# QKV stage: initial loads issued inside the stage, the norm work split into two halves on TensorE and VectorE, and an early ScalarE activation

A Trainium2 kernel in raw Bass, reviewed for correctness before it was run.

## The reference

~~~python
import numpy as np
import jax
import jax.numpy as jnp
def _softmax(x, axis=-1):
    return jax.nn.softmax(x, axis=axis)
def _gelu(x):
    return jax.nn.gelu(x, approximate=True)
def _silu(x):
    return jax.nn.silu(x)
def _sigmoid(x):
    return jax.nn.sigmoid(x)
def _layernorm(x, axis=-1, eps=1e-05):
    m = jnp.mean(x, axis=axis, keepdims=True)
    v = jnp.var(x, axis=axis, keepdims=True)
    return (x - m) / jnp.sqrt(v + eps)
def _scatter_add(tgt, idx, src, axis=0):
    return tgt.at[idx].add(src)
def _segment_sum(src, seg, n):
    return jax.ops.segment_sum(src, seg, n)
kernel_name = 'mk_seq_preln_d1_jaxref_r4_021d00'
def setup_inputs(seed: int=0):
    np.random.seed(seed)
    _w = jnp.asarray
    def _L0_attn_setup():
        import jax, jax.numpy as jnp
        import numpy as np
        B, L, D, H = (2, 512, 256, 16)
        C = D // H
        SCALE = 1.0 / np.sqrt(D).astype(np.float32)
        key = jax.random.key(seed)
        ks = jax.random.split(key, 5)
        return {'x': jax.random.normal(ks[0], (B, L, D), dtype=jnp.float32), 'w_qkv': jax.random.normal(ks[1], (3 * D, D), dtype=jnp.float32) * (1.0 / np.sqrt(D)), 'b_qkv': jax.random.normal(ks[2], (3 * D,), dtype=jnp.float32) * 0.02, 'w_o': jax.random.normal(ks[3], (D, D), dtype=jnp.float32) * (1.0 / np.sqrt(D)), 'b_o': jax.random.normal(ks[4], (D,), dtype=jnp.float32) * 0.02}
    _L0_attn_in = _L0_attn_setup()
    def _L0_ffn_setup():
        import jax, jax.numpy as jnp
        import numpy as np
        E = 8
        G = 4
        LG = 2
        TOPK = 2
        ROUTE_SCALE = 1.0
        def _grouped_mm(x, w, counts):
            counts = counts.astype(jnp.int32)
            if hasattr(jax.lax, 'ragged_dot'):
                return jax.lax.ragged_dot(x, w, counts)
            offs = jnp.cumsum(counts)
            eid = jnp.searchsorted(offs, jnp.arange(x.shape[0]), side='right')
            oh = jax.nn.one_hot(eid, w.shape[0], dtype=x.dtype)
            return jnp.einsum('nd,ne,edh->nh', x, oh, w)
        key = jax.random.key(seed)
        ks = jax.random.split(key, 8)
        bs, slen, dim, hid, shid = (2, 512, 256, 128, 256)
        std = 0.02
        return {'x': jax.random.normal(ks[0], (bs, slen, dim), jnp.float32), 'w_gate': jax.random.normal(ks[1], (E, dim), jnp.float32) * std, 'w1': jax.random.normal(ks[2], (E, dim, hid), jnp.float32) * std, 'w2': jax.random.normal(ks[3], (E, hid, dim), jnp.float32) * std, 'w3': jax.random.normal(ks[4], (E, dim, hid), jnp.float32) * std, 'sw1': jax.random.normal(ks[5], (shid, dim), jnp.float32) * std, 'sw2': jax.random.normal(ks[6], (dim, shid), jnp.float32) * std, 'sw3': jax.random.normal(ks[7], (shid, dim), jnp.float32) * std, 'expert_bias': jnp.zeros((E,), jnp.float32)}
    _L0_ffn_in = _L0_ffn_setup()
    _d = {'L0_attn_x': _L0_attn_in['x'], 'L0_attn_w_qkv': _L0_attn_in['w_qkv'], 'L0_attn_b_qkv': _L0_attn_in['b_qkv'], 'L0_attn_w_o': _L0_attn_in['w_o'], 'L0_attn_b_o': _L0_attn_in['b_o'], 'L0_ffn_w_gate': _L0_ffn_in['w_gate'], 'L0_ffn_w1': _L0_ffn_in['w1'], 'L0_ffn_w2': _L0_ffn_in['w2'], 'L0_ffn_w3': _L0_ffn_in['w3'], 'L0_ffn_sw1': _L0_ffn_in['sw1'], 'L0_ffn_sw2': _L0_ffn_in['sw2'], 'L0_ffn_sw3': _L0_ffn_in['sw3'], 'L0_ffn_expert_bias': _L0_ffn_in['expert_bias']}
    _x0 = _d['L0_attn_x']
    _d['L0_attn_x'] = jax.random.normal(jax.random.fold_in(jax.random.key(seed), 1), (4, 2048, 256), dtype=_x0.dtype)
    del _x0
    return _d
def reference(L0_attn_x, L0_attn_w_qkv, L0_attn_b_qkv, L0_attn_w_o, L0_attn_b_o, L0_ffn_w_gate, L0_ffn_w1, L0_ffn_w2, L0_ffn_w3, L0_ffn_sw1, L0_ffn_sw2, L0_ffn_sw3, L0_ffn_expert_bias):
    def _L0_attn_ref(x, w_qkv, b_qkv, w_o, b_o):
        import jax, jax.numpy as jnp
        import numpy as np
        B, L, D, H = (2, 512, 256, 16)
        C = D // H
        SCALE = 1.0 / np.sqrt(D).astype(np.float32)
        b, l, d = x.shape
        h, c = (H, d // H)
        qkv = jnp.einsum('bld,ed->ble', x, w_qkv) + b_qkv
        q, k, v = jnp.split(qkv, 3, axis=-1)
        q = q.reshape(b, l, h, c)
        k = k.reshape(b, l, h, c)
        v = v.reshape(b, l, h, c)
        attn = jax.nn.softmax(jnp.einsum('blhc,bmhc->bhlm', q, k) * SCALE, axis=-1)
        heads = jnp.einsum('bhlm,bmhc->blhc', attn, v).reshape(b, l, d)
        return jnp.einsum('bld,ed->ble', heads, w_o) + b_o + x
    def _L0_ffn_ref(x, w_gate, w1, w2, w3, sw1, sw2, sw3, expert_bias):
        import jax, jax.numpy as jnp
        import numpy as np
        E = 8
        G = 4
        LG = 2
        TOPK = 2
        ROUTE_SCALE = 1.0
        def _grouped_mm(x, w, counts):
            counts = counts.astype(jnp.int32)
            if hasattr(jax.lax, 'ragged_dot'):
                return jax.lax.ragged_dot(x, w, counts)
            offs = jnp.cumsum(counts)
            eid = jnp.searchsorted(offs, jnp.arange(x.shape[0]), side='right')
            oh = jax.nn.one_hot(eid, w.shape[0], dtype=x.dtype)
            return jnp.einsum('nd,ne,edh->nh', x, oh, w)
        bs, slen, dim = x.shape
        xf = x.reshape(-1, dim)
        N = xf.shape[0]
        logits = xf @ w_gate.T
        scores = jax.nn.softmax(logits.astype(jnp.float32), axis=-1)
        original = scores
        s = (scores + expert_bias).reshape(N, G, E // G)
        group_scores = jax.lax.top_k(s, 2)[0].sum(-1)
        top_groups = jax.lax.top_k(group_scores, LG)[1]
        keep = jnp.zeros((N, G), bool).at[jnp.arange(N)[:, None], top_groups].set(True)
        masked = jnp.where(keep[:, :, None], s, -jnp.inf).reshape(N, E)
        topk_idx = jax.lax.top_k(masked, TOPK)[1]
        weights = (jnp.take_along_axis(original, topk_idx, axis=1) * ROUTE_SCALE).astype(x.dtype)
        counts = jnp.bincount(topk_idx.reshape(-1), length=E)
        flat_idx = topk_idx.reshape(-1)
        routed_in = xf[flat_idx]
        routed_in = (routed_in.astype(jnp.float32) * weights.reshape(-1, 1)).astype(x.dtype)
        h = jax.nn.silu(_grouped_mm(routed_in, w1, counts)) * _grouped_mm(routed_in, w3, counts)
        routed_out = _grouped_mm(h, w2, counts)
        shared = jax.nn.silu(xf @ sw1.T) * (xf @ sw3.T) @ sw2.T
        out = shared.at[flat_idx].add(routed_out)
        return out.reshape(bs, slen, dim)
    x = L0_attn_x
    x = x + _L0_attn_ref(_layernorm(x, axis=-1), L0_attn_w_qkv, L0_attn_b_qkv, L0_attn_w_o, L0_attn_b_o)
    x = x + _L0_ffn_ref(_layernorm(x, axis=-1), L0_ffn_w_gate, L0_ffn_w1, L0_ffn_w2, L0_ffn_w3, L0_ffn_sw1, L0_ffn_sw2, L0_ffn_sw3, L0_ffn_expert_bias)
    return x
_drawn_inputs = setup_inputs
def setup_inputs(seed=0):
    import zlib
    import numpy as np
    out = dict(_drawn_inputs(seed))
    spreads = {'L0_ffn_expert_bias': (0.0, 0.8)}
    factors = {'L0_attn_w_qkv': 2.683,
     'L0_attn_b_qkv': 4.768,
     'L0_attn_b_o': 5.817,
     'L0_ffn_w_gate': 8.0,
     'L0_ffn_w1': 6.951,
     'L0_ffn_w2': 6.058,
     'L0_ffn_w3': 6.819,
     'L0_ffn_sw1': 6.758,
     'L0_ffn_sw2': 6.71,
     'L0_ffn_sw3': 6.699}
    for name, (base, spread) in spreads.items():
        noise = np.random.default_rng([zlib.crc32(name.encode()), seed]).standard_normal(out[name].shape)
        drawn = base * np.exp(spread * noise) if base else spread * noise
        out[name] = jnp.asarray(drawn.astype(out[name].dtype))
    for name, factor in factors.items():
        out[name] = (out[name] * factor).astype(out[name].dtype)
    return out
~~~

## The kernel before

This version passed the check below.

Parts that the change does not touch are left out, as marked.

~~~python
from contextlib import ExitStack, nullcontext
import concourse.bass as bass
from concourse import mybir
F32, BF16, I32 = mybir.dt.float32, mybir.dt.bfloat16, mybir.dt.int32
ALU, ACT, AX = mybir.AluOpType, mybir.ActivationFunctionType, mybir.AxisListType
ds = bass.ds
B, L, D, H = 4, 2048, 256, 16
C = D // H
P = 128
TOK = B * L
TILES = TOK // P
GT = 4
GN = GT * P
GROUPS = TOK // GN
GPB = L // GN
DH = D // P
KT = L // P
HEADS = B * H
HPH = P // C
HID, NE, NG = 128, 8, 4
SCALE = 1.0 / D ** 0.5
EPS = 1e-5
Q_GROUPS = ((0, 3), (1, 2), (2, 1))
K_RUNS = ((0, 3), (0, 2), (0, 1))
SR = 6 * C
LEAST_SUM = 1e-26
NORM_UP = 1.02
# ... lines 28 to 37 left out
NPB = H * P // HEADS
# ... lines 39 to 60 left out
def qkv_stage(nc, sb, sem, ps, m):
    with ExitStack() as ctx:
        xln = sb(ctx, "xln", [P, 2, GT, D], F32)
        xT = sb(ctx, "xT", [P, 2, DH, GN], F32)
        r = sb(ctx, "r", [P, 4, GN], F32)
        r1 = sb(ctx, "r1", [P, 4, GN], F32)
        split = sb(ctx, "split", [P, 2, 4, 3, GN], BF16)
        sq = sb(ctx, "sq", [P, 4, GN], BF16)
        vst = sb(ctx, "vst", [P, 2, H, GT, C], F32)
        st6 = sb(ctx, "st6", [P, 2, GT, 6], F32)
        mv = sb(ctx, "mv", [P, 2, GT, 2], F32)
        veps = sb(ctx, "veps", [P, GT], F32)
        q2 = sb(ctx, "q2", [HPH, 2, 2, GN], F32)
        nmax = sb(ctx, "nmax", [HPH, 2, GROUPS], F32)
        kept, mark, cast = sem("a_kept"), sem("a_mark"), sem("a_cast")
        bn, aggr, veps_ready, rstd_ready, xln_ready = (sem("a_bn"), sem("a_aggr"), sem("a_veps_ready"), sem("a_rstd_ready"),
                                                       sem("a_xln_ready"))
        tr_done, xT_ready, qk_done, v_done, v_evac = (sem("a_tr_done"), sem("a_xT_ready"), sem("a_qk_done"), sem("a_v_done"),
                                                      sem("a_v_evac"))
        r_ready, r1_ready, mid_ready, split_ready = sem("a_r_ready"), sem("a_r1_ready"), sem("a_mid_ready"), sem("a_split_ready")
        stored = [sem("a_stored0"), sem("a_stored1")]
        sq_ready, nrm_done, nrm_red = sem("a_sq_ready"), sem("a_nrm_done"), sem("a_nrm_red")
        shift_ready, shift_stored = sem("a_shift_ready"), sem("a_shift_stored")
        tr = ps[:, 0:2, :]
        qkb = ps[:, 2:4, :]
        vb = ps[:, 4:6, :].rearrange("p a (t d) -> p a t d", t=2)
        nb = [ps[0:HPH, 6, :], ps[0:HPH, 7, :]]
        block = ctx.enter_context(nc.Block())
        @block.sync
        def _(sp):
            def load_x(b):
                for c in range(GPB):
                    sp.dma_start(m.x[:, ds((b * GPB + c) * GT, GT), :], m.xg[ds(b * GPB + c, 1)].rearrange("o p t d -> p (o t) d")).then_inc(m.x_ld, 16)
            def store_qk(b):
                for c in range(GPB):
                    for j in range(4):
                        wait_apart(sp, split_ready, b * (GPB * 4) + (c * 4 + j + 5), mark)
                        sp.dma_start(m.scr[j // 2][:, ds(b * D + (j % 2) * P, P), c * GN:(c + 1) * GN]
                                     .rearrange("s p n -> p s n"),
                                     split[:, c % 2, j, :, :]).then_inc(stored[c % 2], 16)
                    wait_apart(sp, v_evac, b * GPB + (c + 2), mark)
                    sp.dma_start(m.v_dram[:, ds(b * H, H), c * GT * C:(c + 1) * GT * C],
                                 vst[:, c % 2, :, :, :].rearrange("p h t c -> p h (t c)")).then_inc(stored[c % 2], 16)
                    wait_apart(sp, nrm_red, b * (4 * GPB) + (4 * c + 4), mark)
                    sp.dma_start(m.q2_dram[ds(b * H, H), c * GN:(c + 1) * GN].rearrange("(j h) n -> h j n", j=2),
                                 q2[:, c % 2, :, :]).then_inc(stored[c % 2], 16)
            with sp.Fori(0, B - 1) as b:
                wait_apart(sp, m.x_ld, b * (16 * GPB) + 16 * (GPB - 1), mark)
                load_x(b + 1)
                store_qk(b)
            for u in range(2):
                sp.wait_ge(stored[u], 96 * ((B - 1) * GPB // 2 + 1))
            sp.wait_ge(nrm_red, (B - 1) * GPB * 4 + 2)
            turn_norms(nc, sp, m, nmax, 0, B - 1)
            store_qk(B - 1)
            sp.wait_ge(shift_ready, 1)
            sp.dma_start(by_partition(m.shift_dram)[0:(B - 1) * NPB, :], m.shift_all[0:(B - 1) * NPB, :]).then_inc(shift_stored, 16)
            for u in range(2):
                sp.wait_ge(stored[u], 96 * (GROUPS // 2 + 1))
            sp.wait_ge(nrm_red, GROUPS * 4 + 2)
            turn_norms(nc, sp, m, nmax, B - 1, B)
            sp.wait_ge(shift_stored, 16)
            sp.wait_ge(m.late_ld, 16 * len(m.late_loads))
        @block.gpsimd
        def _(pool):
            def norm(g, c):
                wait_apart(pool, aggr, g + 1, mark)
                nc.gpsimd.tensor_scalar(veps[:, :], mv[:, c % 2, :, 1], EPS, None, ALU.add).then_inc(veps_ready, 1)
                pool.wait_ge(veps_ready, g + 1)
                nc.gpsimd.tensor_tensor(m.rstd1[:, ds(g * GT, GT)], veps[:, :], m.mhalf[:, 0:GT], ALU.pow).then_inc(rstd_ready, 1)
            def low_parts(g, c):
                for j in range(4):
                    pool.wait_ge(mid_ready, g * 4 + j + 1)
                    nc.gpsimd.tensor_tensor(split[:, c % 2, j, 2, :], r1[:, j, :], split[:, c % 2, j, 1, :],
                                            ALU.subtract).then_inc(split_ready, 1)
            norm(0, 0)
            norm(1, 1)
            def batch(b, last):
                for c in range(GPB):
                    g = b * GPB + c
                    low_parts(g, c)
                    if not (last and c >= GPB - 2):
                        norm(g + 2, (c + 2) % GPB)
            with pool.Fori(0, B - 1) as b:
                batch(b, False)
            batch(B - 1, True)
        @block.vector
        def _(dve):
            for count, free in ((r_ready, 4), (r1_ready, 4), (split_ready, 4), (xT_ready, 1), (v_done, 2), (v_evac, 1),
                                (nrm_done, 4), (nrm_red, 2), (tr_done, 2), (stored[0], 96), (stored[1], 96)):
                dve.sem_inc(count, free)
            def statistics(g, b, c):
                if c == 0 and b is not None:
                    wait_apart(dve, m.x_ld, b * (16 * GPB) + 16 * (GPB - 1), mark)
                for t in range(GT):
                    last = nc.vector.bn_stats(st6[:, c % 2, t, :], flat(m.x[:, ds(g * GT + t, 1), :]))
                last.then_inc(bn, 1)
                wait_apart(dve, bn, g + 1, mark)
                for t in range(GT):
                    last = nc.vector.bn_aggr(mv[:, c % 2, t, :], st6[:, c % 2, t, :])
                last.then_inc(aggr, 1)
                dve.wait_ge(aggr, g + 1)
                nc.vector.tensor_copy(m.stat1[:, ds(g * GT, GT), :], mv[:, c % 2, :, :]).then_inc(kept, 1)
            def normalise(g, c):
                dve.wait_ge(tr_done, g + 1)
                dve.wait_ge(rstd_ready, g + 1)
                for t in range(GT):
                    nc.vector.tensor_scalar(xln[:, c % 2, t, :], flat(m.x[:, ds(g * GT + t, 1), :]),
                                            mv[:, c % 2, t, 0:1], m.rstd1[:, ds(g * GT + t, 1)],
                                            ALU.subtract, ALU.mult).then_inc(xln_ready, 1)
            def parts(g, c, chunks):
                for j in chunks:
                    n = g * 4 + j
                    dve.wait_ge(r_ready, n + 5)
                    dve.wait_ge(split_ready, n + 1)
                    nc.vector.tensor_tensor(r1[:, j, :], r[:, j, :], split[:, c % 2, j, 0, :],
                                            ALU.subtract).then_inc(r1_ready, 1)
                    dve.wait_ge(nrm_done, n + 1)
                    nc.vector.tensor_tensor(sq[:, j, :], split[:, c % 2, j, 0, :], split[:, c % 2, j, 0, :],
                                            ALU.mult).then_inc(sq_ready, 1)
            def rest(g, b, c):
                dve.wait_ge(v_done, g + 3)
                dve.wait_ge(stored[c % 2], b * 192 + 96 * (c // 2 + 1))
                nc.vector.tensor_tensor(vst[:, c % 2, :, :, :], vb.rearrange("p a t (h c) -> p h (a t) c", c=C),
                                        bcast(m.bv[:, :].rearrange("p (h c) -> p h c", c=C), 2, GT), ALU.add).then_inc(v_evac, 1)
                for j in range(4):
                    dve.wait_ge(nrm_done, g * 4 + j + 5)
                    if j < 2:
                        nc.vector.tensor_scalar(q2[:, c % 2, j, :], nb[j % 2], NORM_UP, None, ALU.mult).then_inc(nrm_red, 1)
                    else:
                        nc.vector.reduce_max(nmax[:, j - 2, ds(g, 1)], nb[j % 2], AX.X).then_inc(nrm_red, 1)
            dve.wait_ge(m.x_first, 16)
            statistics(0, None, 0)
            normalise(0, 0)
            dve.wait_ge(m.w_ld, 16 * len(m.first_loads))
            nc.vector.tensor_copy(m.headsum[:, :], m.headsum_f[:, :])
            nc.vector.tensor_copy(m.identb[:, :], m.ident[:, :]).then_inc(cast, 1)
            dve.wait_ge(m.x_ld, 16 * (GPB - 1))
            statistics(1, 0, 1)
            def batch(b, last):
                for c in range(GPB):
                    g = b * GPB + c
                    parts(g, c, (0, 1))
                    if not (last and c == GPB - 1):
                        normalise(g + 1, (c + 1) % GPB)
                    parts(g, c, (2, 3))
                    rest(g, b, c)
                    if not (last and c >= GPB - 2):
                        statistics(g + 2, b + (c + 2) // GPB, (c + 2) % GPB)
                    if last and c == 1:
                        largest_norms(nc, dve, m, 0, B - 1)
            with dve.Fori(0, B - 1) as b:
                batch(b, False)
            batch(B - 1, True)
            dve.wait_ge(nrm_red, GROUPS * 4 + 2)
            dve.wait_ge(kept, GROUPS)
            dve.wait_ge(cast, 1)
        @block.scalar
        def _(act):
            def turned(g, c):
                act.wait_ge(tr_done, g + 3)
                act.wait_ge(v_done, g + 1)
                nc.scalar.copy(xT[:, c % 2, 0, :], tr[:, 0, :])
                nc.scalar.copy(xT[:, c % 2, 1, :], tr[:, 1, :]).then_inc(xT_ready, 1)
            def biased(g, b, c):
                act.wait_ge(stored[c % 2], b * 192 + 96 * (c // 2 + 1))
                def middle(j):
                    act.wait_ge(r1_ready, g * 4 + j + 5)
                    nc.scalar.copy(split[:, c % 2, j, 1, :], r1[:, j, :]).then_inc(mid_ready, 1)
                for j in range(4):
                    n = g * 4 + j
                    act.wait_ge(qk_done, n + 1)
                    act.wait_ge(r1_ready, n + 1)
                    nc.scalar.activation(split[:, c % 2, j, 0, :], qkb[:, j % 2, :], ACT.Identity, bias=m.bqk[:, j:j + 1])
                    nc.scalar.activation(r[:, j, :], qkb[:, j % 2, :], ACT.Identity, bias=m.bqk[:, j:j + 1]).then_inc(r_ready, 1)
                    if j > 0:
                        middle(j - 1)
                middle(3)
            act.wait_ge(m.w_ld, 16 * len(m.first_loads))
            turned(0, 0)
            def batch(b, last):
                for c in range(GPB):
                    g = b * GPB + c
                    biased(g, b, c)
                    if not (last and c == GPB - 1):
                        turned(g + 1, (c + 1) % GPB)
                    if last and c == 1:
                        root_norms(nc, act, m, 0, B - 1, shift_ready)
            with act.Fori(0, B - 1) as b:
                batch(b, False)
            batch(B - 1, True)
        @block.tensor
        def _(pe):
            pe.wait_ge(m.w_ld, 16 * len(m.first_loads))
            def turn(g, c):
                pe.wait_ge(xT_ready, g + 1)
                for t in range(GT):
                    pe.wait_ge(xln_ready, g * GT + t + 1)
                    for k in range(DH):
                        last = nc.tensor.transpose(tr[:, k, t * P:(t + 1) * P], xln[:, c % 2, t, k * P:(k + 1) * P], m.ident[:, :])
                last.then_inc(tr_done, 1)
            def qk(g, c):
                pe.wait_ge(xT_ready, g + 2)
                for j in range(4):
                    pe.wait_ge(r_ready, g * 4 + j + 3)
                    for k in range(DH):
                        last = nc.tensor.matmul(qkb[:, j % 2, :], m.wqkv[:, k, j * P:(j + 1) * P], xT[:, c % 2, k, :],
                                                start=(k == 0), stop=(k == DH - 1))
                    last.then_inc(qk_done, 1)
            def v(g, c):
                pe.wait_ge(v_evac, g + 1)
                for t in range(GT):
                    for k in range(DH):
                        last = nc.tensor.matmul(vb[:, t // 2, t % 2, :], xT[:, c % 2, k, t * P:(t + 1) * P],
                                                m.wqkv[:, k, 2 * D:3 * D], start=(k == 0), stop=(k == DH - 1))
                last.then_inc(v_done, 1)
            def norms(g):
                for j in range(4):
                    pe.wait_ge(sq_ready, g * 4 + j + 1)
                    pe.wait_ge(nrm_red, g * 4 + j + 1)
                    nc.tensor.matmul(nb[j % 2], m.headsum[:, :], sq[:, j, :], start=True, stop=True).then_inc(nrm_done, 1)
            turn(0, 0)
            pe.wait_ge(cast, 1)
            def batch(b, last):
                for c in range(GPB):
                    g = b * GPB + c
                    qk(g, c)
                    if not (last and c == GPB - 1):
                        turn(g + 1, (c + 1) % GPB)
                    v(g, c)
                    norms(g)
            with pe.Fori(0, B - 1) as b:
                batch(b, False)
            batch(B - 1, True)
def attention_stage(nc, sb_of, sem_of, ps, m, exact):
    run = "_exact" if exact else ""
    def sem(name):
        return sem_of(name + run)
    def sb(ctx, name, shape, dt):
        return sb_of(ctx, name + run, shape, dt)
    def when_needed(eng):
        if not exact:
            return nullcontext()
        return eng.If(eng.value_load(m.flag[0:1, 0:1], min_val=0, max_val=1) == 1)
    stack = SR + (2 if exact else 1)
    PS = 4
    STEPS = 4 * KT
    slot = [s % 3 for s in range(STEPS - 1)] + [1]
    back_to = [next(d for d in range(1, STEPS) if slot[(s - d) % STEPS] == slot[s]) for s in range(STEPS)]
    with ExitStack() as ctx:
        qs = [sb(ctx, f"qs{u}", [stack, L], BF16) for u in range(2)]
        ks = [sb(ctx, f"ks{u}", [stack, L], BF16) for u in range(2)]
        probs = sb(ctx, "probs", [P, PS, L], F32)
        vst = sb(ctx, "vst_b", [P, 2, KT * C], F32)
        vs = sb(ctx, "vs", [P, 2, KT, 2 * C], F32)
        osb = sb(ctx, "osb", [P, 512], F32)
        sums = sb(ctx, "sums", [P, 512], F32)
        rc = sb(ctx, "rc", [P, 512], F32)
        hout = sb(ctx, "hout", [P, 2, 512], F32)
        loaded = sb(ctx, "loaded", [P, 1], F32)
        rcmax = sb(ctx, "rcmax", [P, HEADS], F32)
        worst = sb(ctx, "worst", [P, 1], F32)
        verdict = sb(ctx, "verdict", [1, 2], F32)
        part = sb(ctx, "part", [P, KT, 4], F32)
        rowmax = sb(ctx, "rowmax", [P, KT], F32)
        shift = sb(ctx, "shift", [KT, 2, 2, P], BF16)
        setup, mark = sem("b_setup"), sem("b_mark")
        qk_ld = [sem("b_qk_ld0"), sem("b_qk_ld1")]
        sc_done, exp_done, pv_done, v_staged = sem("b_sc_done"), sem("b_exp_done"), sem("b_pv_done"), sem("b_v_staged")
        v_ld = [sem("b_v_ld0"), sem("b_v_ld1")]
        o_evac, sums_ready, rc_ready, hd_done = sem("b_o_evac"), sem("b_sums_ready"), sem("b_rc_ready"), sem("b_hd_done")
        hd_stored = [sem("b_hd_stored0"), sem("b_hd_stored1")]
        if exact:
            mx_done, mx_red, row_ready, rowT, shi, shift_ready = (
                sem("b_mx_done"), sem("b_mx_red"), sem("b_row_ready"), sem("b_rowT"), sem("b_shi"), sem("b_shift_ready"))
# ... lines 336 to 341 left out
        PAIRS = HEADS // 2
        LOADS = 6 if exact else 7
        block = ctx.enter_context(nc.Block())
        @block.sync
        def _(sp):
            def load(n, u):
                row = 0
                for s, times in Q_GROUPS:
                    src = m.scr[0][s, ds(n * C, C), :]
                    sp.dma_start(qs[u][row:row + times * C, :], bcast(src, 0, times) if times > 1 else src).then_inc(qk_ld[u], 16)
                    row += times * C
                row = 0
# ... lines 354 to 376 left out
            with when_needed(sp):
# ... lines 378 to 393 left out
                for u in range(2):
                    sp.wait_ge(hd_stored[u], 64 * (PAIRS + 1))
        @block.gpsimd
        def _(pool):
            def stage_v(i, u):
                wait_apart(pool, v_ld[u], i * 16 + 16, mark)
                nc.gpsimd.tensor_copy(vs[:, u, :, C:2 * C], vst[:, u, :].rearrange("p (t c) -> p t c", c=C)).then_inc(v_staged, 1)
            with when_needed(pool):
# ... lines 402 to 404 left out
                with pool.Fori(1, PAIRS) as i:
                    for u in range(2):
                        wait_apart(pool, pv_done, i * (2 * KT) + (u - 1) * KT + PS, mark)
                        stage_v(i, u)
        @block.vector
        def _(dve):
            def row_max(n, i, u):
# ... lines 412 to 458 left out
            if not exact:
# ... lines 460 to 467 left out
                dve.wait_ge(fin, 4)
        @block.scalar
        def _(act):
            with when_needed(act):
                if not exact:
                    root_norms(nc, act, m, B - 1, B, shift_ready)
                nc.scalar.activation(loaded[:, :], m.zeros[:, 0:1], ACT.Exp)
                with act.Fori(0, PAIRS) as i:
                    for s in range(STEPS):
# ... lines 477 to 480 left out
                        nc.scalar.activation(probs[:, s // 2 % PS, half * (L // 2):(half + 1) * (L // 2)], sc[slot[s]],
                                             ACT.Exp, scale=SCALE).then_inc(exp_done, 1)
        @block.tensor
        def _(pe):
            def max_scores(n, i, u):
# ... lines 486 to 496 left out
            def scores(i, s, first):
# ... lines 498 to 509 left out
                last.then_inc(sc_done, 1)
            def values(i, u, kt):
                n = 2 * i + u
                if kt == 0:
# ... lines 514 to 520 left out
            def pair(i, first, last):
                for t in range(2 * KT):
                    for s in (2 * t + 3, 2 * t + 4):
                        if not (last and s >= STEPS):
                            scores(i, s, first)
                    values(i, t // KT, t % KT)
            with when_needed(pe):
                pe.wait_ge(setup, 3)
# ... lines 529 to 537 left out
def dense_stage(nc, sb, sem, ps, m):
    with ExitStack() as ctx:
# ... lines 540 to 555 left out
        ab_done, th_ready, sg_ready, g_ready = sem("c_ab_done"), sem("c_th_ready"), sem("c_sg_ready"), sem("c_g_ready")
        so_done, y_ready, stored = sem("c_so_done"), sem("c_y_ready"), sem("c_stored")
        hT_ld = [hT_ld0, hT_ld1]
        half_ready, kept, mark = sem("c_half_ready"), sem("c_kept"), sem("c_mark")
# ... lines 560 to 563 left out
        ab = [ps[:, 4:6, :], ps[:, 6:8, :]]
        block = ctx.enter_context(nc.Block())
        @block.sync
        def _(sp):
            sp.sem_inc(stored, 32)
            def load_heads(b, c):
                sp.dma_start(hT[:, c % 2, :, :], m.heads_dram[ds(b * D, D), c * GN:(c + 1) * GN]
                             .rearrange("(k p) n -> p k n", p=P)).then_inc(hT_ld[c % 2], 16)
            def store_out(g, u):
                wait_apart(sp, y_ready, g + 2, mark)
                sp.dma_start(m.og[ds(g, 1)].rearrange("o p t d -> p (o t) d"), y[:, u, :, :]).then_inc(stored, 16)
                wait_apart(sp, stored, g * 16 + 48, mark)
            def batch(b, last):
                for c in range(GPB):
# ... lines 578 to 585 left out
            batch(B - 1, True)
        @block.gpsimd
        def _(pool):
            for count, free in ((pj_done, 1), (x1_ready, 1), (ftr_done, 1), (fT_ready, 1), (lg_evac, 1), (g_ready, 2),
                                (so_done, 1), (y_ready, 1)):
                pool.sem_inc(count, free)
            with pool.Fori(0, B) as b:
                for c in range(GPB):
# ... lines 594 to 599 left out
                    nc.gpsimd.tensor_tensor(m.rstd2[:, ds(g * GT, GT)], veps[:, :], m.mhalf[:, 0:GT], ALU.pow).then_inc(rstd_ready, 1)
        @block.scalar
        def _(act):
            def feed(g, u):
# ... lines 604 to 612 left out
            with act.Fori(0, GROUPS) as g:
                feed(g, None)
        @block.vector
        def _(dve):
            nc.vector.tensor_scalar(m.sw2h[:, :, :], m.sw2[:, :, :], 0.5, None, ALU.mult).then_inc(half_ready, 1)
# ... lines 618 to 653 left out
            def put_out(g, u):
                dve.wait_ge(so_done, g + 2)
                dve.wait_ge(stored, g * 16 + 16)
                nc.vector.tensor_tensor(y[:, u, :, :], m.x[:, ds(g * GT, GT), :], so, ALU.add).then_inc(y_ready, 1)
            def pair(i, first, last):
# ... lines 659 to 675 left out
            put_out(GROUPS - 1, 1)
        @block.tensor
        def _(pe):
            pe.wait_ge(half_ready, 1)
# ... lines 680 to 728 left out
def routed_stage(nc, sb, sem, ps, m):
    RT = 2 * TILES
    JE = NE * NE
    QT = 2
    STEPS = TILES // QT
    BIG = 3.0e38
    with ExitStack() as ctx:
# ... lines 736 to 740 left out
        ohb = big[:, RT * JE:RT * JE * 3 // 2].bitcast(BF16).rearrange("p (r j e) -> p r j e", j=NE, e=NE)
        rest = RT * JE * 3 // 2
        s8 = [big[:, rest + i * TILES * NE:rest + (i + 1) * TILES * NE].rearrange("p (t e) -> p t e", e=NE) for i in range(5)]
        one = [sb(ctx, f"one{i}", [P, TILES], F32) for i in range(3)]
        s4 = [sb(ctx, f"s4_{i}", [P, TILES, NG], F32) for i in range(5)]
        rest += 5 * TILES * NE
        ohk = big[:, rest:rest + RT * NE].rearrange("p (t k e) -> p t k e", k=2, e=NE)
        ohkw = sb(ctx, "ohkw", [P, TILES, 2, NE], F32)
        wk = sb(ctx, "wk", [P, TILES, 2], F32)
# ... lines 750 to 766 left out
        final = sb(ctx, "final", [NE, D], F32)
        w_ld, rows_ld, a_ld, out_st = sem("d_w_ld"), sem("d_rows_ld"), sem("d_a_ld"), sem("d_out_st")
        step, shifted, exped = sem("d_step"), sem("d_shifted"), sem("d_exped")
        cnt_ready, cnt_sum, x0_ready, x0_tr, x0T_ready, tabs_done, arow_ready, tabs_ready = (
# ... lines 771 to 783 left out
        ob = ps[0:NE, 2, 0:D]
        block = ctx.enter_context(nc.Block())
        @block.sync
        def _(sp):
            for dst, src in ((w1, m.w1_dram), (w3, m.w3_dram)):
                for k in range(DH):
                    sp.dma_start(dst[:, k, :, :], src[:, k * P:(k + 1) * P, :].rearrange("e p h -> p e h")).then_inc(w_ld, 16)
            sp.dma_start(w2[:, :, :], m.w2_dram.rearrange("e p d -> p e d")).then_inc(w_ld, 16)
            sp.dma_start(rows[:, :], m.out_rows).then_inc(rows_ld, 16)
            sp.wait_ge(arow_ready, 1)
# ... lines 794 to 797 left out
            sp.wait_ge(out_st, 16)
        @block.gpsimd
        def _(pool):
            nc.gpsimd.memset(ad[:, :, :], 0.0).then_inc(tabs_ready, 1)
            pool.wait_ge(ohw_ready, 1)
            quarter = RT // 4
            for i in range(4):
                s = slice(i * quarter, (i + 1) * quarter)
                nc.gpsimd.tensor_tensor(ohw[:, s, :, :], bcast(ohkw[:, :, :, :].rearrange("p t k e -> p (t k) e")[:, s, :], 3, NE),
                                        bcast(span[:, s, :], 2, NE), ALU.mult).then_inc(ohw_ready, 1)
        @block.scalar
        def _(act):
            act.wait_ge(shifted, 1)
# ... lines 811 to 825 left out
            for u in range(2):
                tanh(STEPS - 2 + u, u)
        @block.vector
        def _(dve):
            for count in (a_done, sil_ready, sum_done, z_ready, ohT_ready):
# ... lines 831 to 836 left out
            V = nc.vector
# ... lines 838 to 888 left out
            for i in range(4):
# ... lines 890 to 892 left out
                if i == 0:
                    dve.wait_ge(a_ld, 32)
                    dve.wait_ge(tabs_ready, 1)
                    for part in range(3):
                        src = a2 if part == 0 else arest
                        for u in range(2):
                            d = ad[u * JE:(u + 1) * JE, part, u * HID:(u + 1) * HID]
                            link(V.tensor_copy(d, src[u * JE:(u + 1) * JE, :]))
                            if part < 2:
                                link(V.tensor_tensor(arest[u * JE:(u + 1) * JE, :], src[u * JE:(u + 1) * JE, :], d, ALU.subtract))
                    V.memset(reached[:, 0:1, 0:1], 0.0).then_inc(tabs_ready, 1)
            def weigh(q, u):
# ... lines 905 to 925 left out
            V.tensor_tensor(final[:, :], rows[:, :], ob, ALU.add).then_inc(final_ready, 1)
        @block.tensor
        def _(pe):
            pe.wait_ge(x0_ready, 1)
# ... lines 930 to 932 left out
            pe.wait_ge(x0T_ready, 1)
            pe.wait_ge(w_ld, 16 * (2 * DH + 1))
            for a in range(2):
                for k in range(DH):
# ... lines 937 to 948 left out
            gflat = gb.rearrange("p j e -> p (j e)")
            nc.tensor.matmul(gflat, m.zeros[:, :], m.ones[:, 0:JE], start=True, stop=False)
            def turn(q, u):
                pe.wait_ge(ohT_ready, q + 1)
# ... lines 953 to 983 left out
            for q in range(STEPS - 3, STEPS):
                add_up(q, q % 2)
            nc.tensor.matmul(gflat, m.zeros[:, :], m.ones[:, 0:JE], start=False, stop=True).then_inc(g_done, 1)
            pe.wait_ge(h_ready, 1)
            for e in range(NE):
# ... lines 989 to 992 left out
def preln_attention_moe(nc, x, w_qkvT, b_qk, b_v, w_oT, b_o, w_gateT, w1, w2, w3, sw1T, sw2T, sw3T, expert_bias,
                        ident, headsum, iota, upto, rowno, out):
    m = Memory()
    with ExitStack() as outer:
        def sb(ctx, name, shape, dt):
            return ctx.enter_context(nc.sbuf_tensor(name, shape, dt))
        def sem(name):
            return outer.enter_context(nc.semaphore(name))
        outer_sb = lambda name, shape, dt: sb(outer, name, shape, dt)
        ps = outer.enter_context(nc.psum_tensor("ps", [P, 8, 512], F32))
# ... lines 1003 to 1015 left out
        m.bqk = outer_sb("bqk", [P, 4], F32)
        m.bv = outer_sb("bv", [P, D], F32)
        m.bo = outer_sb("bo", [P, D], F32)
        m.ebias = outer_sb("ebias", [P, NE], F32)
        m.ident = outer_sb("ident", [P, P], F32)
        m.identb = outer_sb("identb", [P, P], BF16)
        m.headsum_f = outer_sb("headsum_f", [P, HPH], F32)
        m.headsum = outer_sb("headsum", [P, HPH], BF16)
        m.ones = outer_sb("ones", [P, P], F32)
        m.zeros = outer_sb("zeros", [P, P], F32)
        m.mhalf = outer_sb("mhalf", [P, GT], F32)
        m.iota = outer_sb("iota", [P, NE], F32)
        m.upto = outer_sb("upto", [P, NE, NE], F32)
        m.rowno = outer_sb("rowno", [P, 2 * TILES], F32)
        m.flag = outer_sb("flag", [1, 1], I32)
        m.scr = [nc.dram_tensor(f"{n}_parts", [3, B * D, L], BF16, kind="Internal").ap() for n in ("q", "k")]
        m.q2_dram = nc.dram_tensor("q_norms_squared", [B * H, L], F32, kind="Internal").ap()
        m.k2_dram = nc.dram_tensor("k_norms_squared", [B * H, GPB], F32, kind="Internal").ap()
        m.shift_dram = nc.dram_tensor("bounds", [B * H, L], BF16, kind="Internal").ap()
        m.n_ld, m.k2_stored, m.k2_step = sem("n_ld"), sem("k2_stored"), sem("k2_step")
        m.v_dram = nc.dram_tensor("v", [P, B * H, KT * C], F32, kind="Internal").ap()
        m.heads_dram = nc.dram_tensor("heads", [B * D, L], F32, kind="Internal").ap()
        flat_x = x.rearrange("b l d -> (b l) d")
        flat_out = out.rearrange("b l d -> (b l) d")
        m.xg = flat_x.rearrange("(g t p) d -> g p t d", t=GT, p=P)
        m.og = flat_out.rearrange("(g t p) d -> g p t d", t=GT, p=P)
        m.out_rows = flat_out[0:NE, :]
        m.w1_dram, m.w2_dram, m.w3_dram = w1, w2, w3
        halves = lambda w: w.rearrange("(k p) n -> p k n", p=P)
        m.first_loads = [
            (m.ident[:, :], ident), (m.wqkv[:, :, :], halves(w_qkvT)), (m.headsum_f[:, :], headsum),
            (m.bqk[:, :], b_qk), (m.bv[:, :], b_v.partition_broadcast(P)),
        ]
        m.late_loads = [
            (m.bo[:, :], b_o.partition_broadcast(P)), (m.wo[:, :, :], halves(w_oT)), (m.wg[:, :, :], halves(w_gateT)),
            (m.sw1[:, :, :], halves(sw1T)), (m.sw2[:, :, :], halves(sw2T)), (m.sw3[:, :, :], halves(sw3T)),
            (m.ebias[:, :], expert_bias.partition_broadcast(P)), (m.iota[:, :], iota.partition_broadcast(P)),
            (m.upto[:, :, :], upto.partition_broadcast(P)), (m.rowno[:, :], rowno),
        ]
        m.flatwk = lambda wk, q: wk[:, :, :].rearrange("p t k -> p (t k)")[:, ds(q * 4, 4)]
        m.rowtile = lambda ohb, t: ohb.rearrange("p r j e -> p (r j e)")[:, ds(t * P, P)]
        m.rowhalf = lambda ohw, r: ohw.rearrange("p r j e -> p (r j e)")[:, ds(r * NE * NE, NE * NE)]
        m.x_first, m.x_ld, m.w_ld, m.late_ld = sem("x_first"), sem("x_ld"), sem("w_ld"), sem("late_ld")
        with nc.Block() as block:
            @block.sync
            def _(sp):
                sp.dma_start(m.x[:, 0:GT, :], m.xg[0]).then_inc(m.x_first, 16)
                for dst, src in m.first_loads:
                    sp.dma_start(dst, src).then_inc(m.w_ld, 16)
                for g in range(1, GPB):
                    sp.dma_start(m.x[:, g * GT:(g + 1) * GT, :], m.xg[g]).then_inc(m.x_ld, 16)
                for dst, src in m.late_loads:
                    sp.dma_start(dst, src).then_inc(m.late_ld, 16)
            @block.gpsimd
            def _(pool):
                nc.gpsimd.memset(m.mhalf[:, :], -0.5)
            @block.vector
            def _(dve):
                nc.vector.memset(m.ones[:, :], 1.0)
                nc.vector.memset(m.zeros[:, :], 0.0)
        with ExitStack() as ctx:
            m.q2_all = sb(ctx, "q2_all", [P, HEADS * L // P], F32)
            m.k2_all = sb(ctx, "k2_all", [P, GPB], F32)
            m.k2_max = sb(ctx, "k2_max", [P, 1], F32)
            m.shift_all = sb(ctx, "shift_all", [P, HEADS * L // P], BF16)
            qkv_stage(nc, sb, sem, ps, m)
            attention_stage(nc, sb, sem, ps, m, exact=False)
        attention_stage(nc, sb, sem, ps, m, exact=True)
        dense_stage(nc, sb, sem, ps, m)
        routed_stage(nc, sb, sem, ps, m)
def kernel(**inputs):
    import numpy as np
    import concourse.bacc as bacc
    from concourse.bass_utils import run_bass_kernel_spmd
    whole = {k: np.asarray(v) for k, v in inputs.items()}
    plain = lambda name: np.ascontiguousarray(whole[name])
    turned = lambda name: np.ascontiguousarray(whole[name].T)
    row = np.arange(P)[:, None] * 2 + np.arange(TILES * 2)[None, :] // 2 * (2 * P) + np.arange(TILES * 2)[None, :] % 2
    arrays = {
        "x": plain("L0_attn_x"), "w_qkvT": turned("L0_attn_w_qkv"),
        "b_qk": np.ascontiguousarray(whole["L0_attn_b_qkv"][:2 * D].reshape(4, P).T), "b_v": whole["L0_attn_b_qkv"][2 * D:],
        "w_oT": turned("L0_attn_w_o"), "b_o": plain("L0_attn_b_o"), "w_gateT": turned("L0_ffn_w_gate"),
        "w1": plain("L0_ffn_w1"), "w2": plain("L0_ffn_w2"), "w3": plain("L0_ffn_w3"),
        "sw1T": turned("L0_ffn_sw1"), "sw2T": turned("L0_ffn_sw2"), "sw3T": turned("L0_ffn_sw3"),
        "expert_bias": plain("L0_ffn_expert_bias"),
        "ident": np.eye(P, dtype=np.float32),
        "headsum": np.repeat(np.eye(HPH, dtype=np.float32), C, axis=0),
        "iota": np.arange(NE, dtype=np.float32),
        "upto": np.tril(np.ones((NE, NE), dtype=np.float32)),
        "rowno": row.astype(np.float32),
    }
    nc = bacc.Bacc("TRN2", target_bir_lowering=False, num_devices=1)
    args = [nc.dram_tensor(f"in_{n}", list(a.shape), mybir.dt.from_np(a.dtype), kind="ExternalInput").ap() for n, a in arrays.items()]
    out = nc.dram_tensor("out", [B, L, D], F32, kind="ExternalOutput").ap()
    preln_attention_moe(nc, *args, out)
    r = run_bass_kernel_spmd(nc, [{f"in_{n}": a for n, a in arrays.items()}], core_ids=[0])
    return r.results[0]["out"]
~~~

## The change

The change shortens the start of the kernel and smooths the first stage's pipeline. The input and weight DMAs move from the opening block into the QKV stage's sync program, so the engines no longer reach the first barrier behind the DMA issue. The four norm matmuls per group are split: the query pair runs right after the projections and the key pair after the value matmuls, with VectorE evacuating in the same order. A one-column activation on ScalarE is issued before the weight wait so that its start-up cost overlaps the loads.

~~~diff
--- before.py
+++ after.py
@@ -103,8 +103,15 @@
                                  vst[:, c % 2, :, :, :].rearrange("p h t c -> p h (t c)")).then_inc(stored[c % 2], 16)
                     wait_apart(sp, nrm_red, b * (4 * GPB) + (4 * c + 4), mark)
                     sp.dma_start(m.q2_dram[ds(b * H, H), c * GN:(c + 1) * GN].rearrange("(j h) n -> h j n", j=2),
                                  q2[:, c % 2, :, :]).then_inc(stored[c % 2], 16)
+            sp.dma_start(m.x[:, 0:GT, :], m.xg[0]).then_inc(m.x_first, 16)
+            for dst, src in m.first_loads:
+                sp.dma_start(dst, src).then_inc(m.w_ld, 16)
+            for g in range(1, GPB):
+                sp.dma_start(m.x[:, g * GT:(g + 1) * GT, :], m.xg[g]).then_inc(m.x_ld, 16)
+            for dst, src in m.late_loads:
+                sp.dma_start(dst, src).then_inc(m.late_ld, 16)
             with sp.Fori(0, B - 1) as b:
                 wait_apart(sp, m.x_ld, b * (16 * GPB) + 16 * (GPB - 1), mark)
                 load_x(b + 1)
                 store_qk(b)
@@ -177,16 +184,18 @@
                                             ALU.subtract).then_inc(r1_ready, 1)
                     dve.wait_ge(nrm_done, n + 1)
                     nc.vector.tensor_tensor(sq[:, j, :], split[:, c % 2, j, 0, :], split[:, c % 2, j, 0, :],
                                             ALU.mult).then_inc(sq_ready, 1)
-            def rest(g, b, c):
+            def values(g, b, c):
                 dve.wait_ge(v_done, g + 3)
                 dve.wait_ge(stored[c % 2], b * 192 + 96 * (c // 2 + 1))
                 nc.vector.tensor_tensor(vst[:, c % 2, :, :, :], vb.rearrange("p a t (h c) -> p h (a t) c", c=C),
                                         bcast(m.bv[:, :].rearrange("p (h c) -> p h c", c=C), 2, GT), ALU.add).then_inc(v_evac, 1)
-                for j in range(4):
+            def norms(g, b, c, chunks):
+                for j in chunks:
                     dve.wait_ge(nrm_done, g * 4 + j + 5)
                     if j < 2:
+                        dve.wait_ge(stored[c % 2], b * 192 + 96 * (c // 2 + 1))
                         nc.vector.tensor_scalar(q2[:, c % 2, j, :], nb[j % 2], NORM_UP, None, ALU.mult).then_inc(nrm_red, 1)
                     else:
                         nc.vector.reduce_max(nmax[:, j - 2, ds(g, 1)], nb[j % 2], AX.X).then_inc(nrm_red, 1)
             dve.wait_ge(m.x_first, 16)
@@ -203,9 +212,11 @@
                     parts(g, c, (0, 1))
                     if not (last and c == GPB - 1):
                         normalise(g + 1, (c + 1) % GPB)
                     parts(g, c, (2, 3))
-                    rest(g, b, c)
+                    norms(g, b, c, (0, 1))
+                    values(g, b, c)
+                    norms(g, b, c, (2, 3))
                     if not (last and c >= GPB - 2):
                         statistics(g + 2, b + (c + 2) // GPB, (c + 2) % GPB)
                     if last and c == 1:
                         largest_norms(nc, dve, m, 0, B - 1)
@@ -235,8 +246,9 @@
                     nc.scalar.activation(r[:, j, :], qkb[:, j % 2, :], ACT.Identity, bias=m.bqk[:, j:j + 1]).then_inc(r_ready, 1)
                     if j > 0:
                         middle(j - 1)
                 middle(3)
+            nc.scalar.activation(xT[:, 0, 0, 0:1], m.zeros[:, 0:1], ACT.Identity)
             act.wait_ge(m.w_ld, 16 * len(m.first_loads))
             turned(0, 0)
             def batch(b, last):
                 for c in range(GPB):
@@ -273,10 +285,10 @@
                     for k in range(DH):
                         last = nc.tensor.matmul(vb[:, t // 2, t % 2, :], xT[:, c % 2, k, t * P:(t + 1) * P],
                                                 m.wqkv[:, k, 2 * D:3 * D], start=(k == 0), stop=(k == DH - 1))
                 last.then_inc(v_done, 1)
-            def norms(g):
-                for j in range(4):
+            def norms(g, chunks):
+                for j in chunks:
                     pe.wait_ge(sq_ready, g * 4 + j + 1)
                     pe.wait_ge(nrm_red, g * 4 + j + 1)
                     nc.tensor.matmul(nb[j % 2], m.headsum[:, :], sq[:, j, :], start=True, stop=True).then_inc(nrm_done, 1)
             turn(0, 0)
@@ -284,12 +296,13 @@
             def batch(b, last):
                 for c in range(GPB):
                     g = b * GPB + c
                     qk(g, c)
+                    norms(g, (0, 1))
                     if not (last and c == GPB - 1):
                         turn(g + 1, (c + 1) % GPB)
                     v(g, c)
-                    norms(g)
+                    norms(g, (2, 3))
             with pe.Fori(0, B - 1) as b:
                 batch(b, False)
             batch(B - 1, True)
 def attention_stage(nc, sb_of, sem_of, ps, m, exact):
@@ -1056,17 +1069,8 @@
         m.rowtile = lambda ohb, t: ohb.rearrange("p r j e -> p (r j e)")[:, ds(t * P, P)]
         m.rowhalf = lambda ohw, r: ohw.rearrange("p r j e -> p (r j e)")[:, ds(r * NE * NE, NE * NE)]
         m.x_first, m.x_ld, m.w_ld, m.late_ld = sem("x_first"), sem("x_ld"), sem("w_ld"), sem("late_ld")
         with nc.Block() as block:
-            @block.sync
-            def _(sp):
-                sp.dma_start(m.x[:, 0:GT, :], m.xg[0]).then_inc(m.x_first, 16)
-                for dst, src in m.first_loads:
-                    sp.dma_start(dst, src).then_inc(m.w_ld, 16)
-                for g in range(1, GPB):
-                    sp.dma_start(m.x[:, g * GT:(g + 1) * GT, :], m.xg[g]).then_inc(m.x_ld, 16)
-                for dst, src in m.late_loads:
-                    sp.dma_start(dst, src).then_inc(m.late_ld, 16)
             @block.gpsimd
             def _(pool):
                 nc.gpsimd.memset(m.mhalf[:, :], -0.5)
             @block.vector
~~~

## The check

The check is the build for the chip, then a run in the instruction-level simulator with its race detector on. The run must end, and the outputs must be finite and agree with the reference within bounds. The ways it can end:

A. it passes
B. a data race: two accesses to the same memory (SBUF, PSUM or DRAM) that nothing orders, a PSUM bank conflict among them
C. a semaphore race: a wait that different increments can meet, or an increment or clear that is not ordered with a wait and can change what the wait sees
D. deadlock or hang: instructions wait on each other for ever, whether the build finds the cycle, the simulator stops, or the run times out
E. NaN or inf turns up in an output or on the way
F. wrong values: finite, but they differ from the reference by more than the check allows
G. a read of memory that was never written or still holds another tile's data, or an access out of bounds
H. the build refuses the kernel: no space, an operand or instruction that the hardware rules do not allow, or a check of the builder such as low-precision accumulation
I. the chip stops the program with an error

## The review, before the run

**Norm banks `nb` (PSUM banks 6 and 7).**
- PE writes chunk n = 4g+j after `pe.wait_ge(nrm_red, g * 4 + j + 1)`. With 2 free counts, chunk n-2 has then been evacuated from the same bank.
- PE order is now (g,0),(g,1), turn(g+1), v(g), (g,2),(g,3). VectorE order is norms 0,1, then `values`, then norms 2,3.
- Both sides still count n upward, so each wait keeps its meaning. VectorE waits `nrm_done` at n+5 with 4 free, which is exactly chunk n.
- PE and VectorE never share a bank here.

**Deadlock, traced for group g.**
- `qk(g)` needs `turned(g)` and r of chunk n-2. ScalarE's `middle(0)` itself waits only for VectorE `parts(g,0)`.
- PE `norms(g,(0,1))` needs sq 0 and 1, which come from `parts(g,(0,1))` before `normalise(g+1)`. It also needs reductions (g-1,2) and (g-1,3), which are earlier on VectorE.
- VectorE `parts(g,(2,3))` needs `nrm_done` for (g-1,2) and (g-1,3). PE issues those before `qk(g)`.
- `values(g)` needs `v(g)`, which follows `turn(g+1)`. That needs `normalise(g+1)`, already past on VectorE.
- PE (g,2) needs reduction (g,0), which VectorE does before `values`.
- No cycle was found. The last batch drops `turn` and `normalise` for its last group.

**`q2`, two slots.**
- The write now precedes `values`, whose wait on `stored` used to cover it. The change adds `dve.wait_ge(stored[c % 2], b * 192 + 96 * (c // 2 + 1))` before each q2 write.
- Each group posts 6 DMAs × 16 = 96 on its parity, and 96 are free at the start. For b=1, c=2 the wait is 384 = 96 free + 3 earlier same-parity groups, so group g-2 is fully stored.
- Stores of group g cannot fill that count early. ScalarE waits for the same value before writing `split`.
- SP stores q2 at `nrm_red` ≥ 4g+4, meaning 4g+2 reductions, so both halves are written.
- `vst` keeps its own wait in `values`.

**Moved loads.**
- `x_first` gets 16, `w_ld` 5×16 = 80 and `x_ld` 3×16 = 48. `late_ld` gets 10×16.
- The issues precede SP's first wait on `x_ld` ≥ 48, so SP cannot block itself. `load_x(1)` stays behind 48, so its increments cannot satisfy the 48 wait early.
- VectorE waits `x_first`, `w_ld` and `x_ld`. ScalarE and PE wait `w_ld`. GpSimd reads none of these tensors directly.
- SP still waits `late_ld` before the stage ends.
- The old loads also outlived the opening block, so no reader depended on that block for them.

**`xT`, `sq`, `r1`, `split`, `tr`, `vb`.**
- Their waits are untouched. `turned(g+2)` still waits for `v(g)`.
- `sq[:, j]` is still held by `nrm_done` n+1, meaning chunk n-4.

**The early activation deserves the least trust:** `nc.scalar.activation(xT[:, 0, 0, 0:1], m.zeros[:, 0:1], ACT.Identity)`.
- It reads `m.zeros`, which VectorE memsets in the opening block without a semaphore. The order rests on the all-engine barrier at the block's end, including for ScalarE, which has no program in that block. A barrier that drains all five engines closes it.
- It writes a column that `turned(0, 0)` overwrites, on the same engine and with no completion wait between. This is write after write only, because ScalarE never reads `xT`. The Trainium skill's PSUM page calls the ScalarE queue strict FIFO.
- The passing version already relies on in-order completion here: only the second of two ScalarE operations carries `r_ready` or `xT_ready`. PE accumulation also rewrites the same bytes without waits.
- The hazard in the skill's VectorE page is a same-engine read after write, which this is not.
- PE reads `xT` only after the second copy's increment.

**Build and numerics.**
- Helper names are local, and `rest` has no caller left in the visible VectorE program. Two register-valued waits before one VectorE operation already occurred in `normalise`.
- No arithmetic changes, and the scratch column is finite.

Chances: A 83%, B 9%, C 2%, D 3%, E 0.5%, F 0.5%, G 1%, H 0.5%, I 0.5%.

Forecast: A.

## The result

The version failed with a data race.

~~~text
RaceCondition: Single-core race (core 0)
WRITE(xT) without proper synchronization with prior op WRITE(xT) which is Activation instruction #1, but this WRITE is only synchronized with Activation instructions through #0.
Prior Instruction I-1434 : ACT Activation out=[dt.float32@xT_set:[[2048, 128], [1, 1]]] in=[dt.float32@zeros_set:[[128, 128], [1, 1]], 0, 1, 0] func=ActivationFunctionType.Identity 
Current Instruction I-1438 : ACT TensorCopy wait:S[a_v_done]>=1 out=[dt.float32@xT_set:[[2048, 128], [1, 512]]] in=[dt.float32@ps_set:[[4096, 128], [1, 512]]] 
~~~

## The repair

A later version passed the same check. Against the failing version:

~~~diff
--- before.py
+++ after.py
@@ -66,18 +66,19 @@
         r1 = sb(ctx, "r1", [P, 4, GN], F32)
         split = sb(ctx, "split", [P, 2, 4, 3, GN], BF16)
         sq = sb(ctx, "sq", [P, 4, GN], BF16)
         vst = sb(ctx, "vst", [P, 2, H, GT, C], F32)
         st6 = sb(ctx, "st6", [P, 2, GT, 6], F32)
         mv = sb(ctx, "mv", [P, 2, GT, 2], F32)
         veps = sb(ctx, "veps", [P, GT], F32)
         q2 = sb(ctx, "q2", [HPH, 2, 2, GN], F32)
         nmax = sb(ctx, "nmax", [HPH, 2, GROUPS], F32)
+        loaded = sb(ctx, "loaded_a", [P, 1], F32)
         kept, mark, cast = sem("a_kept"), sem("a_mark"), sem("a_cast")
         bn, aggr, veps_ready, rstd_ready, xln_ready = (sem("a_bn"), sem("a_aggr"), sem("a_veps_ready"), sem("a_rstd_ready"),
                                                        sem("a_xln_ready"))
         tr_done, xT_ready, qk_done, v_done, v_evac = (sem("a_tr_done"), sem("a_xT_ready"), sem("a_qk_done"), sem("a_v_done"),
                                                       sem("a_v_evac"))
         r_ready, r1_ready, mid_ready, split_ready = sem("a_r_ready"), sem("a_r1_ready"), sem("a_mid_ready"), sem("a_split_ready")
         stored = [sem("a_stored0"), sem("a_stored1")]
         sq_ready, nrm_done, nrm_red = sem("a_sq_ready"), sem("a_nrm_done"), sem("a_nrm_red")
         shift_ready, shift_stored = sem("a_shift_ready"), sem("a_shift_stored")
@@ -241,19 +242,19 @@
                 for j in range(4):
                     n = g * 4 + j
                     act.wait_ge(qk_done, n + 1)
                     act.wait_ge(r1_ready, n + 1)
                     nc.scalar.activation(split[:, c % 2, j, 0, :], qkb[:, j % 2, :], ACT.Identity, bias=m.bqk[:, j:j + 1])
                     nc.scalar.activation(r[:, j, :], qkb[:, j % 2, :], ACT.Identity, bias=m.bqk[:, j:j + 1]).then_inc(r_ready, 1)
                     if j > 0:
                         middle(j - 1)
                 middle(3)
-            nc.scalar.activation(xT[:, 0, 0, 0:1], m.zeros[:, 0:1], ACT.Identity)
+            nc.scalar.activation(loaded[:, :], m.zeros[:, 0:1], ACT.Identity)
             act.wait_ge(m.w_ld, 16 * len(m.first_loads))
             turned(0, 0)
             def batch(b, last):
                 for c in range(GPB):
                     g = b * GPB + c
                     biased(g, b, c)
                     if not (last and c == GPB - 1):
                         turned(g + 1, (c + 1) % GPB)
                     if last and c == 1:
~~~

## Which parts matter

Each of these was run through the same check:

- only the part of the repair at lines 75 to 75 (from `kept, mark, cast = sem("a_kept"), sem("a_mark"), sem("a_cast")`) of the failing version: failed with a data race, as before

## Why

The fault is one added line on ScalarE:

`nc.scalar.activation(xT[:, 0, 0, 0:1], m.zeros[:, 0:1], ACT.Identity)`

It writes column 0 of half 0 in slot 0 of `xT` and carries no `then_inc`. The next ScalarE operation that writes is the first copy in `turned(0, 0)`, `nc.scalar.copy(xT[:, c % 2, 0, :], tr[:, 0, :])`. With c = 0 it covers all 512 columns of the same half and slot, so the two writes overlap in one column on 128 partitions.

The tool message fits this pair exactly. I-1434 reads `zeros` and writes `xT` with innermost count 1, and only the added line does that. I-1438 writes 512 columns of `xT` from `ps` and waits `a_v_done` >= 1. That is `act.wait_ge(v_done, g + 1)` at g = 0.

Nothing that the copy waits for depends on the activation:

- `w_ld` >= 80 is posted by five DMAs.
- `v_done` >= 1 is already met by the 2 that VectorE adds at the start with `dve.sem_inc(count, free)`.
- `tr_done` >= 3 is 2 free counts plus the one from PE's `turn(0, 0)`. That `turn` waits `xT_ready` >= 1, which VectorE's free count meets, and `xln_ready`, which VectorE posts. VectorE's path to it runs through `x_first`, its own counts and GpSimd's `rstd_ready`.

No chain therefore starts at ScalarE after the activation. The first increment ScalarE posts in the stage is `xT_ready`, on the second copy, which is too late. This is the sense of "only synchronized with Activation instructions through #0" against "Activation instruction #1". For these two ScalarE writes, program order alone did not count as ordering for the detector.

Later rewrites of `xT` are ordered by a chain. The copies for group g post `xT_ready`, PE waits for it in `qk`, `v(g)` posts `v_done`, and `turned(g+2)` waits `v_done` >= g+3. With 2 free counts, that means `v(g)` has finished. The new activation joined the buffer outside that chain.

The repair has two parts. It allocates `loaded_a`, a private `[P, 1]` tile, and points the activation at it. Allocating alone still failed with a data race as before, so the changed destination is what removes the fault. The allocation is needed only because the new destination needs a name; the changed destination without it is not run.

This is a cure, not a way of silencing the check. After it, no other instruction in the stage touches the scratch column, so there is no pair left to order. The activation's value is never used, so nothing is lost.

The repaired version keeps the moved loads, the split norm work and the extra `stored` waits, and it passes. Those parts have nothing to do with the failure.

Keeping the `xT` destination and adding an increment on the activation with a wait before `turned(0, 0)` should also order the pair; this is not run. The evidence does not settle whether the detector would accept any weaker same-engine order.

## On a chip

Nothing shown settles whether a chip would be harmed. The Trainium skill's page "VectorE: DVE Perf Modes" measures stale same-engine reads without a semaphore, but not two writes on ScalarE, and by the code the copy also waits for the weight loads and PE's transposes, so a late landing looks unlikely. If the activation did land after the copy and before PE's reads, the first token's column in half 0 of `xT` would hold zeros and its q, k and v would be wrong.

## The review in hindsight

The review picked the right line as "The early activation deserves the least trust", identified the overlapping write and saw that no completion wait lay between. It then closed the doubt and forecast A, with B at 9%.

The step that went wrong is the inference drawn from two sentences that are true in themselves: "This is write after write only, because ScalarE never reads `xT`. The Trainium skill's PSUM page calls the ScalarE queue strict FIFO." It assumed that FIFO issue is enough for a race detector when two writes overlap. Having noted that no completion wait lay between the writes, it did not treat the missing semaphore path as the fault.

The support it offered does not bear on this. "only the second of two ScalarE operations carries `r_ready` or `xT_ready`" is true, but those pairs write disjoint memory. A later increment there vouches for an earlier operation to a waiter; it does not order two overlapping writes. PE rewriting PSUM in an accumulation is another engine.

The code showed the answer. The ScalarE rewrites of `r`, `split` and `xT` in this stage wait on a count that leads back to the earlier write: `r` through `r1_ready`, `split` through `stored`, `xT` through `v_done`. Starting from the free counts, `v_done` >= 1 and `tr_done` >= 3 lead back to nothing on ScalarE. The attention stage's equivalent line, `nc.scalar.activation(loaded[:, :], m.zeros[:, 0:1], ACT.Exp)`, writes a tile of its own.

## What to carry to other kernels

When a throwaway instruction is added to warm up an engine, give its output a tile that no other instruction in the stage touches. If it borrows a live buffer, trace a path of waits or explicit drains from the last earlier access of those bytes to its write, and from its write to the next access, even when, as here, both are on ScalarE. Counts granted free at the start can satisfy the first waits without leading back to the earlier write, so do that trace for the first trip too.
